# A change to a kernel

A Trainium2 kernel in raw Bass. Each change is traced through the code before it is run; then its result is given, and at the end why.

## The kernel

This version passes the check below.

~~~python
from contextlib import ExitStack
import concourse.bass as bass
import numpy as np
from concourse import mybir
F32 = mybir.dt.float32
F32R = mybir.dt.float32r
I32 = mybir.dt.int32
ALU = mybir.AluOpType
ACT = mybir.ActivationFunctionType
AX_X = mybir.AxisListType.X
P = 128
F = 512
FC = F // P
N = 512
T = N // P
M = 20
L = 11
H = 16
DH = F // H
D = 2
H4 = P // DH
HG = H // H4
GD = HG * D
BLK = H4 * M
S = GD * BLK
SH = S // 2
SC = S // P
G2 = HG // 2
GE = FC * G2
LG = 3
WR = 3
NEG = -9000000000000000.0
SCALE = 1.0 / np.sqrt(DH)
def build(nc, B, a, out):
    KV = B * M
    RC = 2 * B
    RQ = RC + 2
    VB_ROWS = (P // M) * M
    v_chunks = [(r, min(VB_ROWS, KV - r)) for r in range(0, KV, VB_ROWS)]
    with ExitStack() as ctx:
        def sb(name, shape, dt=F32, stack=ctx):
            return stack.enter_context(nc.sbuf_tensor(name, shape, dt))
        def sem(name):
            return ctx.enter_context(nc.semaphore(name))
        gen = ctx.enter_context(nc.psum_tensor("gen", [P, 2, 512], F32))
        aff = ctx.enter_context(nc.psum_tensor("aff", [P, 2, 2, 512], F32))
        tp = ctx.enter_context(nc.psum_tensor("tp", [P, 2, 512], F32))
        w1h, w1l = sb("w1h", [P, FC, F], F32R), sb("w1l", [P, FC, F], F32R)
        wq = sb("wq", [P, HG, D, F])
        ident = sb("ident", [P, P])
        pmask = sb("pmask", [P, HG, 2, H4])
        wb = sb("wb", [P, L + 1])
        onehot = sb("onehot", [RQ, B])
        thr = sb("thr", [RQ, 2])
        ones34 = sb("ones34", [P, RQ])
        qb = sb("qb", [RQ, F], F32R)
        qsel = sb("qsel", [RQ, N], F32R)
        bosum = sb("bosum", [P, HG])
        x = [sb(f"x{s}", [P, FC, N]) for s in range(2)]
        bd = sb("bd", [P, GD, 2, H4, M])
        msk = sb("msk", [P, T, D, M, L], I32)
        prod = sb("prod", [P, T, D * M, L])
        vb = sb("vb", [P, T, D, M])
        cond = sb("cond", [P, T, D, M])
        neg = sb("neg", [P, T, D, M])
        bx = sb("bx", [P, T, D, M])
        cb = sb("cb", [P, S])
        khc = sb("khc", [P, 2, GD, M])
        vc = sb("vc", [P, SC, 2, DH])
        mx = sb("mx", [P, T, GD * H4])
        ssum = sb("ssum", [P, T, GD * H4])
        rcp = sb("rcp", [P, T, GD * H4])
        xs = sb("xs", [P, 2, N])
        xh, xl = sb("xh", [P, FC, N], F32R), sb("xl", [P, FC, N], F32R)
        def slots(*held):
            made = {}
            for k in range(max(len(h) for h in held)):
                with ExitStack() as own:
                    for n, h in enumerate(held):
                        name, shape, dt = h[min(k, len(h) - 1)]
                        made.setdefault(name, sb(name if k < len(h) else f"{name}_held{k}", shape, dt, own))
            return made
        weights, feats = [P, FC, D, F], [P, FC, KV]
        pro = slots(
            [("wself", [P, 2, FC, F], F32)],
            [("kvx", feats, F32), ("kvl", feats, F32R)],
            [("qhi", [RQ, F], F32R)],
            [("bqd", [P, GD, GD * H4], F32)],
            [("wkT", weights, F32), ("wkl", weights, F32R)],
            [("wkh", weights, F32R)],
            [("sfkvh", feats, F32R)],
            [("kvq", [RQ, B, M], F32R)],
            [("c4", [GD * H4, B, M], F32)],
            [("q4", [P, FC, RQ], F32)],
            [("woT", weights, F32), ("wol", weights, F32R)],
            [("rows", [1, FC * D * F], F32), ("woh", weights, F32R)],
            [("sfkvl", feats, F32R)],
            [("kvh", feats, F32R)],
            [("bkc", [P, GD], F32)],
            [("bo", [P, D, HG], F32)])
        wkT, wkh, wkl, woT, woh, wol = (pro[n] for n in ("wkT", "wkh", "wkl", "woT", "woh", "wol"))
        kvx, kvh, kvl, kvq, sfkvh, sfkvl = (pro[n] for n in ("kvx", "kvh", "kvl", "kvq", "sfkvh", "sfkvl"))
        qhi, bqd, c4, q4, rows, bkc, bo = (pro[n] for n in ("qhi", "bqd", "c4", "q4", "rows", "bkc", "bo"))
        w1raw, w2T = pro["wself"][:, 0], pro["wself"][:, 1]
        kh = pro["wself"][:].rearrange("p w c f -> p (w c f)")[:, 0:B * GD * M].rearrange("p (b g m) -> p b g m", b=B, g=GD)
        vsb = x[1][:].rearrange("p c n -> p (c n)").rearrange("p (g h t e) -> p g h t e", g=GD, h=H4, t=2)
        sfh, sfl = sb("sfh", [P, FC, N], F32R), sb("sfl", [P, FC, N], F32R)
        sff = [sb("sff0", [P, FC, N])]
        gh, gl = sb("gh", [P, FC, 2, S], F32R), sb("gl", [P, FC, 2, S], F32R)
        z = sb("z", [P, T, S])
        sff.append(sb("sff1", [P, FC, N]))
        wth, wtl = sb("wth", [P, WR, N], F32R), sb("wtl", [P, WR, N], F32R)
        vbh, vbl = sb("vbh", [P, HG, 2, H4, DH], F32R), sb("vbl", [P, HG, 2, H4, DH], F32R)
        kh_dram = nc.dram_tensor("kh_scratch", (P, B * GD * M), F32, kind="Internal").ap()
        c_dram = nc.dram_tensor("c_scratch", (B, S), F32, kind="Internal").ap()
        v_dram = nc.dram_tensor("v_scratch", (B, S, 2 * DH), F32, kind="Internal").ap()
        s_small, s_q4, s_w1, s_w2, s_kvx = sem("small_in"), sem("q4_in"), sem("w1_in"), sem("w2_in"), sem("kvx_in")
        s_wk, s_wo, s_wq = sem("wk_in"), sem("wo_in"), sem("wq_in")
        s_zero, s_w1h, s_w1l, s_kvh, s_kvl = sem("zeroed"), sem("w1_high"), sem("w1_low"), sem("kvx_high"), sem("kvx_low")
        s_wkh, s_wkl, s_woh, s_wol = sem("wk_high"), sem("wk_low"), sem("wo_high"), sem("wo_low")
        s_q, s_qhi, s_qb, s_kvs, s_kvq = sem("q_ready"), sem("q_high"), sem("qb_done"), sem("kv_sums"), sem("kv_sel")
        s_sfk, s_sfkh, s_sfkl = sem("kv_feat"), sem("kv_feat_high"), sem("kv_feat_low")
        s_kp, s_k, s_cp, s_c4 = sem("k_ready"), sem("k_done"), sem("bqk_ready"), sem("bqk_done")
        s_vp, s_vhi, s_vlo, s_bo = sem("v_ready"), sem("v_high_done"), sem("v_low_done"), sem("bout_sum")
        s_cst, s_vst = sem("bqk_stored"), sem("v_stored")
        s_xin = [[sem(f"x{s}_in{c}") for c in range(FC)] for s in range(2)]
        s_out = [sem("out_stored0"), sem("out_stored1")]
        s_mskin, s_khin, s_cin, s_vin = sem("mask_in"), sem("kh_in"), sem("bqk_in"), sem("v_in")
        s_xh, s_xl, s_xl2, s_xs = (sem("x_high_done"), sem("x_low_done"), sem("x_low_done2"),
                                   sem("x_sums"))
        s_rs, s_nz = sem("rowsum_ready"), sem("qsel_done")
        s_sf, s_sff, s_sfl = sem("sf_ready"), sem("sf_full_done"), sem("sf_low_done")
        s_bd = sem("k_blocks_done")
        s_g, s_gh, s_gl = sem("g_ready"), sem("g_high_done"), sem("g_low_done")
        s_aff, s_z, s_mx = sem("scores_ready"), sem("z_done"), sem("max_done")
        s_sub, s_exp, s_sum, s_rcp, s_w = (sem("shifted"), sem("exp_done"), sem("sum_done"),
                                           sem("recip_done"), sem("weights_done"))
        s_tp, s_wth, s_wtl = sem("transposed"), sem("wt_high_done"), sem("wt_low_done")
        s_vb, s_pv, s_u, s_relu, s_y = (sem("v_blocks_done"), sem("attn_ready"), sem("sum_sf_done"),
                                        sem("relu_done"), sem("out_done"))
        s_prod, s_vred, s_cond, s_neg, s_mk, s_bx = (sem("label_prod"), sem("label_sum"), sem("cond_done"),
                                                     sem("neg_done"), sem("label_bias_done"), sem("bias_done"))
        block = ctx.enter_context(nc.Block())
        SMALL = 8
        RS, SF, PV = (1 + 2 * FC, 0), (2 + 2 * FC, 1), (1 + FC, 2 + 3 * FC)
        def bank(use):
            return use % 2
        def g_part(g, f, k):
            return g[:, f].rearrange("p b (g e) -> p g b e", g=HG)[:, 2 * k:2 * k + 2]
        def g_bank(k):
            return aff[:, k, :, 0:SH].rearrange("p g (b e) -> p g b e", b=2)
        def batches(eng, body):
            if B > 2:
                with eng.Fori(0, B // 2 - 1) as i:
                    for par in range(2):
                        body(i * 2 + par, par, i, 2)
            body(B - 2, 0, B // 2 - 1, 1)
            body(B - 1, 1, B // 2 - 1, 0)
        @block.sync
        def _(sp):
            def load_x(b, slot, c):
                sp.dma_start(x[slot][:, c, :], a["x"][bass.ds(b, 1), :, c].rearrange("o p n -> p (o n)")).then_inc(s_xin[slot][c], 16)
            def load_mask(b):
                sp.dma_start(msk[:].rearrange("p t d m l -> p t (d m l)"),
                             a["mask"][bass.ds(b, 1)].rearrange("o t p e -> p (o t) e")).then_inc(s_mskin, 16)
            def load_k(pair):
                sp.dma_start(khc[:].rearrange("p b g m -> p (b g m)"),
                             kh_dram[:, bass.ds(pair * (2 * GD * M), 2 * GD * M)]).then_inc(s_khin, 16)
            def load_c(b):
                sp.dma_start(cb[:], c_dram[bass.ds(b, 1)].to_broadcast([P, S])).then_inc(s_cin, 16)
            def load_v(b):
                sp.dma_start(vc[:].rearrange("p c t g -> p c (t g)"),
                             v_dram[bass.ds(b, 1)].rearrange("o (c p) e -> p (o c) e", p=P)).then_inc(s_vin, 16)
            sp.dma_start(w2T, a["w2T"]).then_inc(s_w2, 16)
            sp.dma_start(q4[:], a["q4"]).then_inc(s_q4, 16)
            sp.dma_start(rows[:, 0:RQ + F], a["rows"]).then_inc(s_q4, 16)
            sp.dma_start(w1raw, a["w1T"]).then_inc(s_w1, 16)
            sp.dma_start(kvx[:], a["kvx"]).then_inc(s_kvx, 16)
            for dst, src in ((thr, "thr"), (ones34, "ones34"), (onehot, "onehot"), (bkc, "bkc"), (bqd, "bqd"), (wb, "wb"),
                             (pmask, "pmask"), (bo, "bo")):
                sp.dma_start(dst[:], a[src]).then_inc(s_small, 16)
            sp.dma_start(wkT[:], a["wkT"]).then_inc(s_wk, 16)
            for c in range(FC):
                load_x(0, 0, c)
            sp.dma_start(woT[:], a["woT"]).then_inc(s_wo, 16)
            sp.dma_start(wq[:], a["wq"]).then_inc(s_wq, 16)
            sp.dma_start(ident[:], a["ident"]).then_inc(s_wq, 16)
            load_mask(0)
            sp.wait_ge(s_k, GD)
            half = B * GD * M // 2
            for s in range(2):
                sp.dma_start(kh_dram[:, s * half:(s + 1) * half],
                             kh.rearrange("p b g m -> p (b g m)")[:, s * half:(s + 1) * half]).then_inc(s_out[s], 16)
            for s in range(2):
                sp.wait_ge(s_out[s], 16)
            load_k(0)
            sp.wait_ge(s_c4, 1)
            sp.dma_start(c_dram.rearrange("b (g m) -> g b m", g=GD * H4), c4[:]).then_inc(s_cst, 16)
            sp.wait_ge(s_cst, 16)
            load_c(0)
            v_rows = v_dram.rearrange("b (i m) e -> b m i e", m=M)
            for c, (r, nr) in enumerate(v_chunks):
                sp.wait_ge(s_vlo, D * (c + 1))
                for i in range(nr // M):
                    sp.dma_start(v_rows[r // M + i], vsb[i * M:(i + 1) * M].rearrange("p g h t e -> p (g h) (t e)")).then_inc(s_vst, 16)
            sp.wait_ge(s_mk, 1)
            load_mask(1)
            sp.wait_ge(s_vst, 16 * B)
            for c in range(FC):
                load_x(1, 1, c)
            load_v(0)
            def batch(b, slot, i, ahead):
                if ahead == 2 and slot == 0:
                    sp.wait_ge(s_bd, i + 1)
                    load_k(i + 1)
                if ahead >= 1:
                    sp.wait_ge(s_bx, b * T + T)
                    load_c(b + 1)
                if ahead >= 2:
                    sp.wait_ge(s_mk, b + 2)
                    load_mask(b + 2)
                if ahead >= 1:
                    sp.wait_ge(s_vb, b + 1)
                    load_v(b + 1)
                for j in range(HG):
                    sp.wait_ge(s_y, b * HG + (j + 1))
                    sp.dma_start(out[bass.ds(b, 1), :, j].rearrange("o p n -> p (o n)"), sff[slot][:, j, :]).then_inc(s_out[slot], 16)
                    if ahead >= 2:
                        load_x(b + 2, slot, j)
                if ahead < 2:
                    sp.wait_ge(s_out[slot], i * (16 * HG) + 16 * HG + 16)
            batches(sp, batch)
        @block.tensor
        def _(pe):
            def query():
                pe.wait_ge(s_q4, 32)
                pe.wait_ge(s_w2, 16)
                for c in range(FC):
                    nc.tensor.matmul(gen[0:RQ, 0, :], q4[:, c, :], w2T[:, c, :], start=(c == 0), stop=False)
                nc.tensor.matmul(gen[0:RQ, 0, :], rows[:, 0:RQ], rows[:, RQ:RQ + F], start=False, stop=True).then_inc(s_q, 1)
            def key_self_feat():
                pe.wait_ge(s_small, 16 * SMALL)
                pe.wait_ge(s_kvx, 16)
                for c in range(FC):
                    mm = nc.tensor.matmul(gen[0:RQ, 1, 0:KV], ones34[:], kvx[:, c, :], start=(c == 0), stop=(c == FC - 1))
                mm.then_inc(s_kvs, 1)
                pe.wait_ge(s_kvl, 1)
                for f in range(FC):
                    cols = slice(f * P, (f + 1) * P)
                    for c in range(FC):
                        if f == 0:
                            pe.wait_ge(s_w1l, c + 1)
                        parts(aff[:, f // 2, f % 2, 0:KV], (w1h[:, c, cols], w1l[:, c, cols]), (kvh[:, c, :], kvl[:, c, :]), c == 0, False)
                pe.wait_ge(s_qb, 1)
                pe.wait_ge(s_kvq, 1)
                for f in range(FC):
                    nc.tensor.matmul(aff[:, f // 2, f % 2, 0:KV], qb[:, f * P:(f + 1) * P], kvq[:].rearrange("r b m -> r (b m)"),
                                     start=False, stop=True).then_inc(s_sfk, 1)
            def keys():
                pe.wait_ge(s_sfkl, FC)
                for g in range(GD):
                    if g >= 2:
                        pe.wait_ge(s_k, g - 1)
                    cols = slice((g // D) * P, (g // D + 1) * P)
                    for c in range(FC):
                        if g == 0:
                            pe.wait_ge(s_wkl, c + 1)
                        mm = parts(gen[:, g % 2, 0:KV], (wkh[:, c, g % D, cols], wkl[:, c, g % D, cols]),
                                   (sfkvh[:, c, :], sfkvl[:, c, :]), c == 0, c == FC - 1)
                    mm.then_inc(s_kp, 1)
                pe.wait_ge(s_k, GD)
                for g in range(GD):
                    mm = nc.tensor.matmul(aff[0:GD * H4, 0, 0, 0:KV].rearrange("h (b m) -> h b m", m=M), bqd[:, g, :], kh[:, :, g, :],
                                          start=(g == 0), stop=(g == GD - 1))
                mm.then_inc(s_cp, 1)
            def values(c):
                r, nr = v_chunks[c]
                for d in range(D):
                    n = c * D + d
                    if n >= 2:
                        pe.wait_ge(s_vlo, n - 1)
                    for f in range(FC):
                        if n == 0:
                            pe.wait_ge(s_wol, f + 1)
                        mm = parts(tp[0:nr, d, :], (sfkvh[:, f, r:r + nr], sfkvl[:, f, r:r + nr]), (woh[:, f, d, :], wol[:, f, d, :]),
                                   f == 0, f == FC - 1)
                    mm.then_inc(s_vp, 1)
            def parts(acc, lhs, rhs, first, last):
                (lh, ll), (rh, rl) = lhs, rhs
                nc.tensor.matmul(acc, lh, rh, start=first, stop=False)
                nc.tensor.matmul(acc, lh, rl, start=False, stop=False)
                return nc.tensor.matmul(acc, ll, rh, start=False, stop=last)
            def row_sums(n, odd):
                pe.wait_ge(s_xs, n * 2 + 2)
                nc.tensor.matmul(gen[0:RQ, bank(RS[odd]), :], ones34[:], xs[:, 0, :], start=True, stop=True).then_inc(s_rs, 1)
            def self_feat(n, odd, f):
                if f >= 2:
                    pe.wait_ge(s_sfl, n * FC + (f - 1))
                if f == 1:
                    pe.wait_ge(s_nz, n + 1)
                acc = gen[:, bank(SF[odd] + f), :]
                cols = slice(f * P, (f + 1) * P)
                for c in range(FC):
                    if f == 0:
                        if c < FC // 2:
                            pe.wait_ge(s_xl, n * (FC // 2) + (c + 1))
                        else:
                            pe.wait_ge(s_xl2, n * (FC // 2) + (c - FC // 2 + 1))
                    parts(acc, (w1h[:, c, cols], w1l[:, c, cols]), (xh[:, c, :], xl[:, c, :]), c == 0, False)
                if f == 0:
                    pe.wait_ge(s_nz, n + 1)
                nc.tensor.matmul(acc, qb[:, cols], qsel[:], start=False, stop=True).then_inc(s_sf, 1)
            def key_products(pair, f, first=False):
                if f == 0:
                    pe.wait_ge(s_bd, pair + 1)
                    if not first:
                        pe.wait_ge(s_z, pair * (2 * T))
                for hg in range(HG):
                    if f > 0 and hg % 2 == 0:
                        pe.wait_ge(s_gl, pair * GE + (f - 1) * G2 + (hg // 2 + 1))
                    for d in range(D):
                        mm = nc.tensor.matmul(aff[:, hg // 2, hg % 2, 0:SH].rearrange("p (b d e) -> p b d e", b=2, d=D)[:, :, d],
                                              wq[:, hg, d, f * P:(f + 1) * P], bd[:, hg * D + d].rearrange("p b h m -> p b (h m)"),
                                              start=True, stop=True)
                    if hg % 2 == 1:
                        mm.then_inc(s_g, 1)
            def scores(b, slot, pair, tiles):
                pe.wait_ge(s_sfl, b * FC + FC)
                pe.wait_ge(s_gl, pair * GE + GE)
                for t in tiles:
                    if t >= 2:
                        pe.wait_ge(s_z, b * T + (t - 1))
                    for f in range(FC):
                        sh, sl = sfh[:, f, t * P:(t + 1) * P], sfl[:, f, t * P:(t + 1) * P]
                        for i, (s, g) in enumerate(((sh, gh), (sh, gl), (sl, gh))):
                            for half in range(2):
                                mm = nc.tensor.matmul(aff[:, t % 2, half, 0:SH], s, g[:, f, slot, half * SH:(half + 1) * SH],
                                                      start=(f == 0 and i == 0), stop=(f == FC - 1 and i == 2))
                    mm.then_inc(s_aff, 1)
            def transposes(b, slot, c):
                if c == 0:
                    pe.wait_ge(s_w, b * T + T)
                if c >= 2:
                    pe.wait_ge(s_wtl, b * SC + (c - 1))
                for t in range(T):
                    mm = nc.tensor.transpose(tp[:, (slot * SC + c) % 2, t * P:(t + 1) * P], z[:, t, c * P:(c + 1) * P], ident[:])
                mm.then_inc(s_tp, 1)
            def attend(b, slot, j, ahead):
                if j == 0:
                    pe.wait_ge(s_vb, b + 1)
                if j < 2 and ahead >= 1:
                    pe.wait_ge(s_sfl, (b + 1) * FC + (FC - 1 + j))
                if j >= 2:
                    pe.wait_ge(s_u, b * HG + (j - 1))
                pe.wait_ge(s_wtl, b * SC + (j + 2))
                for k in range(2):
                    mm = parts(gen[:, bank(PV[slot] + j), :],
                               (vbh[:, j, k].rearrange("p h g -> p (h g)"), vbl[:, j, k].rearrange("p h g -> p (h g)")),
                               (wth[:, (j + k) % WR, :], wtl[:, (j + k) % WR, :]), k == 0, k == 1)
                mm.then_inc(s_pv, 1)
            query()
            key_self_feat()
            keys()
            values(0)
            pe.wait_ge(s_wq, 32)
            row_sums(0, 0)
            self_feat(0, 0, 0)
            self_feat(0, 0, 1)
            values(1)
            self_feat(0, 0, 2)
            key_products(0, 0, True)
            key_products(0, 1, True)
            for c in range(2, len(v_chunks)):
                values(c)
            self_feat(0, 0, 3)
            key_products(0, 2, True)
            key_products(0, 3, True)
            def batch(b, slot, i, ahead):
                n, odd = b + 1, 1 - slot
                next_g = ahead >= 1 and slot == 1
                scores(b, slot, i, range(T - 1))
                if ahead >= 1:
                    row_sums(n, odd)
                scores(b, slot, i, range(T - 1, T))
                if ahead >= 1:
                    for f in range(FC - 1):
                        self_feat(n, odd, f)
                if next_g:
                    key_products(i + 1, 0)
                transposes(b, slot, 0)
                transposes(b, slot, 1)
                if ahead >= 1:
                    self_feat(n, odd, FC - 1)
                if next_g:
                    key_products(i + 1, 1)
                transposes(b, slot, 2)
                transposes(b, slot, 3)
                for j in range(HG):
                    attend(b, slot, j, ahead)
                    if next_g and j < 2:
                        key_products(i + 1, j + 2)
                    if j + 4 < SC:
                        transposes(b, slot, j + 4)
            batches(pe, batch)
        @block.scalar
        def _(act):
            def x_high(n, slot, i, c):
                act.wait_ge(s_xin[slot][c], i * 16 + 16)
                nc.scalar.activation(xh[:, c, :], x[slot][:, c, :], ACT.Copy).then_inc(s_xh, 1)
            def labels(n, some):
                for l in some:
                    last = nc.scalar.activation(prod[:, :, :, l], msk[:, :, :, :, l].rearrange("p t d m -> p t (d m)"), ACT.Copy, scale=wb[:, l:l + 1])
                last.then_inc(s_prod, 1)
            def evict_sf(n, slot, f):
                act.wait_ge(s_sf, n * FC + (f + 1))
                src = gen[:, bank(SF[slot] + f), :]
                nc.scalar.activation(sfh[:, f, :], src, ACT.Copy)
                nc.scalar.activation(sff[slot][:, f, :], src, ACT.Identity, bias=bosum[:, f:f + 1]).then_inc(s_sff, 1)
            def k_blocks(pair):
                act.wait_ge(s_khin, pair * 16 + 16)
                for h in range(H4):
                    r = slice(h * DH, (h + 1) * DH)
                    last = nc.scalar.activation(bd[r, :, :, h, :], khc[r].rearrange("p b g m -> p g b m"), ACT.Copy)
                last.then_inc(s_bd, 1)
            def evict_g(pair, f):
                for k in range(G2):
                    act.wait_ge(s_g, pair * GE + f * G2 + (k + 1))
                    nc.scalar.activation(g_part(gh, f, k), g_bank(k), ACT.Copy).then_inc(s_gh, 1)
            def evict_wt(b, slot, c):
                act.wait_ge(s_tp, b * SC + (c + 1))
                if c >= WR:
                    act.wait_ge(s_pv, b * HG + (c - WR + 1))
                nc.scalar.activation(wth[:, c % WR, :], tp[:, (slot * SC + c) % 2, :], ACT.Copy).then_inc(s_wth, 1)
            def relu(b, slot, j):
                act.wait_ge(s_u, b * HG + (j + 1))
                nc.scalar.activation(sff[slot][:, j, :], sff[slot][:, j, :], ACT.Relu).then_inc(s_relu, 1)
            def value_high(c):
                r, nr = v_chunks[c]
                for d in range(D):
                    act.wait_ge(s_vp, c * D + d + 1)
                    if c > 0 and d == 0:
                        act.wait_ge(s_vst, 16 * (r // M))
                    vv = vsb[0:nr].rearrange("p (g d) h t e -> p d g h t e", d=D)
                    for g in range(HG):
                        hi = nc.scalar.activation(vv[:, d, g, :, 0, :].bitcast(F32R),
                                                  tp[0:nr, d, g * P:(g + 1) * P].rearrange("p (h e) -> p h e", h=H4), ACT.Copy)
                    hi.then_inc(s_vhi, 1)
            act.wait_ge(s_w1, 16)
            for c in range(FC):
                nc.scalar.activation(w1h[:, c], w1raw[:, c], ACT.Copy).then_inc(s_w1h, 1)
            act.wait_ge(s_kvx, 16)
            nc.scalar.activation(kvh[:], kvx[:], ACT.Copy).then_inc(s_kvh, 1)
            act.wait_ge(s_wk, 16)
            for c in range(FC):
                nc.scalar.activation(wkh[:, c], wkT[:, c], ACT.Copy).then_inc(s_wkh, 1)
            for f in range(FC):
                act.wait_ge(s_sfk, f + 1)
                nc.scalar.activation(sfkvh[:, f, :], aff[:, f // 2, f % 2, 0:KV], ACT.Copy).then_inc(s_sfkh, 1)
            for c in range(FC):
                x_high(0, 0, 0, c)
            act.wait_ge(s_wo, 16)
            for c in range(FC):
                nc.scalar.activation(woh[:, c], woT[:, c], ACT.Copy).then_inc(s_woh, 1)
            act.wait_ge(s_cp, 1)
            nc.scalar.activation(c4[:].rearrange("h b m -> h (b m)"), aff[0:GD * H4, 0, 0, 0:KV], ACT.Copy).then_inc(s_c4, 1)
            value_high(0)
            act.wait_ge(s_zero, 1)
            k_blocks(0)
            act.wait_ge(s_mskin, 16)
            for g in range(LG):
                labels(0, range(g, L, LG))
            act.wait_ge(s_bo, 1)
            for s in range(2):
                act.wait_ge(s_out[s], 16)
            evict_sf(0, 0, 0)
            evict_sf(0, 0, 1)
            value_high(1)
            evict_sf(0, 0, 2)
            evict_g(0, 0)
            evict_g(0, 1)
            for c in range(2, len(v_chunks)):
                value_high(c)
            evict_sf(0, 0, 3)
            evict_g(0, 2)
            evict_g(0, 3)
            def batch(b, slot, i, ahead):
                n, other = b + 1, 1 - slot
                if ahead >= 1:
                    act.wait_ge(s_sf, b * FC + FC)
                    for c in range(FC):
                        x_high(n, other, i + slot, c)
                for t in range(T):
                    if ahead >= 1 and t == T - 1:
                        act.wait_ge(s_out[other], (i + slot) * (16 * HG) + 16)
                        evict_sf(n, other, 0)
                    act.wait_ge(s_sub, b * T + (t + 1))
                    nc.scalar.activation(z[:, t, :], z[:, t, :], ACT.Exp).then_inc(s_exp, 1)
                    if ahead >= 1 and t < LG:
                        if t == 0:
                            act.wait_ge(s_mskin, n * 16 + 16)
                            act.wait_ge(s_vred, b * D + D)
                        labels(n, range(t, L, LG))
                if ahead >= 1:
                    evict_sf(n, other, 1)
                    if slot == 1:
                        k_blocks(i + 1)
                    evict_sf(n, other, 2)
                next_g = ahead >= 1 and slot == 1
                if next_g:
                    evict_g(i + 1, 0)
                evict_wt(b, slot, 0)
                evict_wt(b, slot, 1)
                if ahead >= 1:
                    evict_sf(n, other, FC - 1)
                if next_g:
                    evict_g(i + 1, 1)
                evict_wt(b, slot, 2)
                for j in range(HG):
                    if j + WR < SC:
                        evict_wt(b, slot, j + WR)
                    if next_g and j < 2:
                        evict_g(i + 1, j + 2)
                    relu(b, slot, j)
            batches(act, batch)
        @block.vector
        def _(dve):
            def select(n, slot):
                dve.wait_ge(s_rs, n + 1)
                nc.vector.tensor_scalar(qsel[:], gen[0:RQ, bank(RS[slot]), :], thr[:, 0:1], onehot[:, bass.ds(n, 1)],
                                        ALU.not_equal, ALU.mult).then_inc(s_nz, 1)
            def x_low(n, slot):
                for c in range(FC // 2, FC):
                    dve.wait_ge(s_xh, n * FC + (c + 1))
                    nc.vector.tensor_tensor(xl[:, c, :], x[slot][:, c, :], xh[:, c, :].bitcast(F32), ALU.subtract).then_inc(s_xl2, 1)
            def x_sums(n, slot):
                dve.wait_ge(s_xh, n * FC + FC)
                nc.vector.tensor_tensor(xs[:], x[slot][:, 0:2], x[slot][:, 2:4], ALU.add).then_inc(s_xs, 1)
                dve.wait_ge(s_xs, n * 2 + 1)
                nc.vector.tensor_tensor(xs[:, 0], xs[:, 0], xs[:, 1], ALU.add).then_inc(s_xs, 1)
            def sf_low(n, slot, f):
                dve.wait_ge(s_sff, n * FC + (f + 1))
                nc.vector.tensor_tensor(sfl[:, f, :], gen[:, bank(SF[slot] + f), :], sfh[:, f, :].bitcast(F32),
                                        ALU.subtract).then_inc(s_sfl, 1)
            def g_low(pair, f):
                for k in range(G2):
                    dve.wait_ge(s_gh, pair * GE + f * G2 + (k + 1))
                    nc.vector.tensor_tensor(g_part(gl, f, k), g_bank(k), g_part(gh, f, k).bitcast(F32), ALU.subtract).then_inc(s_gl, 1)
            def wt_low(b, slot, c):
                dve.wait_ge(s_wth, b * SC + (c + 1))
                nc.vector.tensor_tensor(wtl[:, c % WR, :], tp[:, (slot * SC + c) % 2, :], wth[:, c % WR, :].bitcast(F32),
                                        ALU.subtract).then_inc(s_wtl, 1)
            def add_sf(b, slot, j):
                dve.wait_ge(s_pv, b * HG + (j + 1))
                nc.vector.tensor_tensor(sff[slot][:, j, :], gen[:, bank(PV[slot] + j), :], sff[slot][:, j, :],
                                        ALU.add).then_inc(s_u, 1)
            def label_sum(n, d):
                if d == 0:
                    dve.wait_ge(s_prod, n * LG + LG)
                nc.vector.tensor_reduce(vb[:, :, d, :], prod[:, :, d * M:(d + 1) * M], AX_X, ALU.add).then_inc(s_vred, 1)
            def label_mask(n):
                dve.wait_ge(s_mskin, n * 16 + 16)
                nc.vector.tensor_reduce(cond[:], msk[:], AX_X, ALU.add).then_inc(s_cond, 1)
                dve.wait_ge(s_cond, n + 1)
                nc.vector.tensor_scalar(neg[:], cond[:], 0.0, NEG, ALU.is_le, ALU.mult).then_inc(s_neg, 1)
            def label_bias(n):
                dve.wait_ge(s_vred, n * D + D)
                dve.wait_ge(s_neg, n + 1)
                nc.vector.scalar_tensor_tensor(bx[:], vb[:], wb[:, L:L + 1], neg[:], ALU.add, ALU.add).then_inc(s_mk, 1)
            def shift(b, t):
                dve.wait_ge(s_aff, b * T + (t + 1))
                dve.wait_ge(s_bx, b * T + (t + 1))
                zt = z[:, t, :].rearrange("p (s e) -> p s e", s=2)
                nc.vector.tensor_tensor(zt, aff[:, t % 2, :, 0:SH], zt, ALU.add).then_inc(s_z, 1)
                dve.wait_ge(s_z, b * T + (t + 1))
                nc.vector.tensor_reduce(mx[:, t, :], z[:, t, :].rearrange("p (g m) -> p g m", m=M), AX_X, ALU.max).then_inc(s_mx, 1)
            def total(b, t):
                dve.wait_ge(s_exp, b * T + (t + 1))
                nc.vector.tensor_reduce(ssum[:, t, :], z[:, t, :].rearrange("p (g m) -> p g m", m=M), AX_X, ALU.add).then_inc(s_sum, 1)
                dve.wait_ge(s_sum, b * T + (t + 1))
                nc.vector.reciprocal(rcp[:, t, :], ssum[:, t, :]).then_inc(s_rcp, 1)
            def value_low(c):
                r, nr = v_chunks[c]
                for d in range(D):
                    dve.wait_ge(s_vhi, c * D + d + 1)
                    vv = vsb[0:nr].rearrange("p (g d) h t e -> p d g h t e", d=D)
                    for g in range(HG):
                        lo = nc.vector.tensor_tensor(vv[:, d, g, :, 1, :], tp[0:nr, d, g * P:(g + 1) * P].rearrange("p (h e) -> p h e", h=H4),
                                                     vv[:, d, g, :, 0, :], ALU.subtract)
                    lo.then_inc(s_vlo, 1)
            def key(g):
                dve.wait_ge(s_kp, g + 1)
                nc.vector.tensor_scalar(kh[:, :, g, :], gen[:, g % 2, 0:KV].rearrange("p (b m) -> p b m", m=M), bkc[:, g:g + 1], float(SCALE),
                                        ALU.add, ALU.mult).then_inc(s_k, 1)
            nc.vector.memset(bd[:], 0.0).then_inc(s_zero, 1)
            for c in range(FC):
                dve.wait_ge(s_w1h, c + 1)
                nc.vector.tensor_tensor(w1l[:, c], w1raw[:, c], w1h[:, c].bitcast(F32), ALU.subtract).then_inc(s_w1l, 1)
            dve.wait_ge(s_kvh, 1)
            dve.wait_ge(s_kvs, 1)
            nc.vector.tensor_tensor(kvl[:], kvx[:], kvh[:].bitcast(F32), ALU.subtract).then_inc(s_kvl, 1)
            dve.wait_ge(s_small, 16 * SMALL)
            dve.wait_ge(s_q, 1)
            nc.vector.tensor_copy(qhi[:], gen[0:RQ, 0, :]).then_inc(s_qhi, 1)
            nc.vector.scalar_tensor_tensor(kvq[:], gen[0:RQ, 1, 0:KV].rearrange("r (b m) -> r b m", m=M), thr[:, 0:1],
                                           onehot[:].unsqueeze(2).to_broadcast([RQ, B, M]), ALU.not_equal, ALU.mult).then_inc(s_kvq, 1)
            dve.wait_ge(s_qhi, 1)
            nc.vector.scalar_tensor_tensor(qb[:], qhi[:].bitcast(F32), thr[:, 1:2], gen[0:RQ, 0, :], ALU.mult, ALU.add).then_inc(s_qb, 1)
            nc.vector.tensor_tensor(bosum[:], bo[:, 0], bo[:, 1], ALU.add).then_inc(s_bo, 1)
            for c in range(FC):
                dve.wait_ge(s_wkh, c + 1)
                nc.vector.tensor_tensor(wkl[:, c], wkT[:, c], wkh[:, c].bitcast(F32), ALU.subtract).then_inc(s_wkl, 1)
            for f in range(FC):
                dve.wait_ge(s_sfkh, f + 1)
                nc.vector.tensor_tensor(sfkvl[:, f, :], aff[:, f // 2, f % 2, 0:KV], sfkvh[:, f, :].bitcast(F32), ALU.subtract).then_inc(s_sfkl, 1)
            for g in range(GD):
                key(g)
                if g >= GD - FC:
                    c = g - (GD - FC)
                    dve.wait_ge(s_woh, c + 1)
                    nc.vector.tensor_tensor(wol[:, c], woT[:, c], woh[:, c].bitcast(F32), ALU.subtract).then_inc(s_wol, 1)
            x_sums(0, 0)
            x_low(0, 0)
            value_low(0)
            select(0, 0)
            sf_low(0, 0, 0)
            sf_low(0, 0, 1)
            value_low(1)
            label_mask(0)
            sf_low(0, 0, 2)
            g_low(0, 0)
            label_sum(0, 0)
            g_low(0, 1)
            label_sum(0, 1)
            label_bias(0)
            for c in range(2, len(v_chunks)):
                value_low(c)
            sf_low(0, 0, 3)
            g_low(0, 2)
            g_low(0, 3)
            def batch(b, slot, i, ahead):
                n, other = b + 1, 1 - slot
                shift(b, 0)
                shift(b, 1)
                if ahead >= 1:
                    x_sums(n, other)
                total(b, 0)
                shift(b, 2)
                if ahead >= 1:
                    x_low(n, other)
                    select(n, other)
                total(b, 1)
                shift(b, 3)
                total(b, 2)
                if ahead >= 1:
                    sf_low(n, other, 0)
                total(b, 3)
                if ahead >= 1:
                    label_mask(n)
                    sf_low(n, other, 1)
                    for d in range(D):
                        label_sum(n, d)
                    label_bias(n)
                    sf_low(n, other, 2)
                next_g = ahead >= 1 and slot == 1
                if next_g:
                    g_low(i + 1, 0)
                wt_low(b, slot, 0)
                wt_low(b, slot, 1)
                if ahead >= 1:
                    sf_low(n, other, FC - 1)
                if next_g:
                    g_low(i + 1, 1)
                wt_low(b, slot, 2)
                for j in range(HG):
                    add_sf(b, slot, j)
                    if j + WR < SC:
                        wt_low(b, slot, j + WR)
                    if next_g and j < 2:
                        g_low(i + 1, j + 2)
            batches(dve, batch)
        @block.gpsimd
        def _(pool):
            def x_low(n, slot, c):
                pool.wait_ge(s_xh, n * FC + (c + 1))
                nc.gpsimd.tensor_tensor(xl[:, c, :], x[slot][:, c, :], xh[:, c, :].bitcast(F32), ALU.subtract).then_inc(s_xl, 1)
            def v_blocks(n):
                pool.wait_ge(s_vin, n * 16 + 16)
                for part, dst in enumerate((vbh, vbl)):
                    for k in range(2):
                        last = nc.gpsimd.tensor_tensor(
                            dst[:, :, k], vc[:, k:k + HG, part, :].unsqueeze(2).to_broadcast([P, HG, H4, DH]),
                            pmask[:, :, k, :].unsqueeze(3).to_broadcast([P, HG, H4, DH]), ALU.mult)
                last.then_inc(s_vb, 1)
            def bias(n, t):
                for d in range(D):
                    last = nc.gpsimd.tensor_tensor(
                        z[:, t, :].rearrange("p (g d h m) -> p g d h m", g=HG, d=D, h=H4)[:, :, d],
                        cb[:].rearrange("p (g d h m) -> p g d h m", g=HG, d=D, h=H4)[:, :, d],
                        bx[:, t, d, :].unsqueeze(1).unsqueeze(1).to_broadcast([P, HG, H4, M]), ALU.add)
                last.then_inc(s_bx, 1)
            def heads(v, t):
                return v[:, t, :].unsqueeze(2).to_broadcast([P, GD * H4, M])
            def zt(t):
                return z[:, t, :].rearrange("p (g m) -> p g m", m=M)
            def sub_max(b, t):
                pool.wait_ge(s_mx, b * T + (t + 1))
                nc.gpsimd.tensor_tensor(zt(t), zt(t), heads(mx, t), ALU.subtract).then_inc(s_sub, 1)
            def normalise(b, t):
                pool.wait_ge(s_rcp, b * T + (t + 1))
                nc.gpsimd.tensor_tensor(zt(t), zt(t), heads(rcp, t), ALU.mult).then_inc(s_w, 1)
            pool.wait_ge(s_small, 16 * SMALL)
            for c in range(FC // 2):
                x_low(0, 0, c)
            pool.wait_ge(s_mk, 1)
            pool.wait_ge(s_cin, 16)
            pool.wait_ge(s_vp, D * len(v_chunks))
            bias(0, 0)
            bias(0, 1)
            def batch(b, slot, i, ahead):
                n = b + 1
                if ahead >= 1:
                    x_low(n, 1 - slot, 0)
                sub_max(b, 0)
                bias(b, 2)
                if ahead >= 1:
                    x_low(n, 1 - slot, 1)
                sub_max(b, 1)
                bias(b, 3)
                normalise(b, 0)
                sub_max(b, 2)
                normalise(b, 1)
                sub_max(b, 3)
                normalise(b, 2)
                normalise(b, 3)
                v_blocks(b)
                for j in range(HG):
                    pool.wait_ge(s_relu, b * HG + (j + 1))
                    nc.gpsimd.tensor_tensor(sff[slot][:, j, :], sff[slot][:, j, :], x[slot][:, j, :], ALU.add).then_inc(s_y, 1)
                    if ahead >= 1 and j % 2 == 1:
                        if j == 1:
                            pool.wait_ge(s_mk, n + 1)
                            pool.wait_ge(s_cin, n * 16 + 16)
                            pool.wait_ge(s_tp, b * SC + SC)
                        bias(n, j // 2)
            batches(pool, batch)
def kernel(x, cond_1024, mask_BxSxSx11_ik0, L0_cond_W_self, L0_cond_b_self, L0_cond_w_bias, L0_cond_b_bias,
           L0_cond_Wq, L0_cond_bq, L0_cond_Wk, L0_cond_bk, L0_cond_Wout, L0_cond_bout):
    import concourse.bacc as bacc
    from concourse.bass_utils import run_bass_kernel_spmd
    f32 = np.float32
    B = x.shape[0]
    x, q, adj = np.asarray(x), np.asarray(cond_1024), np.asarray(mask_BxSxSx11_ik0)
    Ws, Wq, Wk, Wo = (np.asarray(v) for v in (L0_cond_W_self, L0_cond_Wq, L0_cond_Wk, L0_cond_Wout))
    bq, bk, bo, bs = (np.asarray(v) for v in (L0_cond_bq, L0_cond_bk, L0_cond_bout, L0_cond_b_self))
    wbias, bbias = np.asarray(L0_cond_w_bias), np.asarray(L0_cond_b_bias)
    RQ = 2 * B + 2
    def chunked(wT):
        return np.ascontiguousarray(wT.reshape(FC, P, *wT.shape[1:]).swapaxes(0, 1))
    ins = {}
    ins["x"] = np.ascontiguousarray(x.reshape(B, N, FC, P).transpose(0, 3, 2, 1))
    edges = np.stack([adj[:, :, :M, :], adj[:, :M].transpose(0, 2, 1, 3)], axis=2)
    ins["mask"] = np.ascontiguousarray(edges.reshape(B, T, P, D * M * L))
    ins["w1T"] = chunked(Ws[:, :F].T)
    ins["w2T"] = chunked(Ws[:, F:].T)
    ins["wq"] = np.ascontiguousarray(Wq.reshape(D, HG, P, F).transpose(2, 1, 0, 3))
    ins["wkT"] = chunked(Wk.transpose(2, 0, 1))
    ins["woT"] = chunked(Wo.reshape(D, F, F).transpose(2, 0, 1))
    q4 = np.zeros((F, RQ), f32)
    q4[:, :B] = q.T
    q4[:, B:2 * B] = q.T
    ins["q4"] = chunked(q4)
    ind = np.zeros(RQ, f32)
    ind[2 * B:] = 1
    ins["rows"] = np.concatenate([ind, bs])[None]
    ins["bo"] = np.ascontiguousarray(bo.reshape(D, HG, P).transpose(2, 0, 1))
    ins["kvx"] = np.ascontiguousarray(x[:, :M].reshape(B * M, FC, P).transpose(2, 1, 0))
    ins["bkc"] = np.ascontiguousarray(bk.reshape(D, HG, P).transpose(2, 1, 0).reshape(P, GD))
    bqd = np.zeros((H4, DH, HG, D, HG, D, H4), f32)
    for hg, d, h in np.ndindex(HG, D, H4):
        bqd[h, :, hg, d, hg, d, h] = bq.reshape(D, HG, H4, DH)[d, hg, h]
    ins["bqd"] = bqd.reshape(P, GD, GD * H4)
    ins["wb"] = np.ascontiguousarray(np.broadcast_to(np.concatenate([wbias, bbias.reshape(1)]), (P, L + 1)))
    ins["ident"] = np.eye(P, dtype=f32)
    r = np.arange(RQ)
    onehot = ((r[:, None] % B == np.arange(B)) | (r[:, None] >= 2 * B)).astype(f32)
    ins["onehot"] = onehot
    ins["thr"] = np.stack([(r >= 2 * B), -((r >= B) & (r != 2 * B)).astype(f32)], axis=1).astype(f32)
    ins["ones34"] = np.ascontiguousarray(np.broadcast_to((r < 2 * B).astype(f32), (P, RQ)))
    p, j, k, h = np.ogrid[:P, :HG, :2, :H4]
    row = (j + k) * P + p
    ins["pmask"] = ((row // (D * BLK) == j) & (row // M % H4 == h)).astype(f32)
    nc = bacc.Bacc("TRN2", target_bir_lowering=False, num_devices=1)
    aps = {}
    for name, v in ins.items():
        aps[name] = nc.dram_tensor(f"in_{name}", v.shape, mybir.dt.from_np(v.dtype), kind="ExternalInput").ap()
    out = nc.dram_tensor("out_y", (B, P, FC, N), F32, kind="ExternalOutput").ap()
    build(nc, B, aps, out)
    res = run_bass_kernel_spmd(nc, [{f"in_{n}": v for n, v in ins.items()}], core_ids=[0])
    y = res.results[0]["out_y"]
    return np.ascontiguousarray(y.transpose(0, 3, 2, 1).reshape(B, N, F))
~~~

## The check

Each version is built for the chip and then run in the instruction-level simulator with its race detector on. The run must end, and the outputs must be finite and agree with the reference within bounds. A version can fail by a data race, a semaphore race, a deadlock, NaN or inf, wrong values, a read of memory that it has not written, or a refusal by the build. The simulator fills memory that was never written with NaN and refuses most reads of bytes that still belong to an earlier tile.

## Change 1, to the kernel above

~~~diff
--- before.py
+++ after.py
@@ -28,7 +28,7 @@
 G2 = HG // 2
 GE = FC * G2
 LG = 3
-WR = 3
+WR = 4
 NEG = -9000000000000000.0
 SCALE = 1.0 / np.sqrt(DH)
 def build(nc, B, a, out):
@@ -324,13 +324,15 @@
                                               start=True, stop=True)
                     if hg % 2 == 1:
                         mm.then_inc(s_g, 1)
-            def scores(b, slot, pair, tiles):
+            def scores(b, slot, pair, ahead):
                 pe.wait_ge(s_sfl, b * FC + FC)
                 pe.wait_ge(s_gl, pair * GE + GE)
-                for t in tiles:
+                for t in range(T):
                     if t >= 2:
                         pe.wait_ge(s_z, b * T + (t - 1))
                     for f in range(FC):
+                        if ahead >= 1 and t == T - 1 and f == FC // 2:
+                            row_sums(b + 1, 1 - slot)
                         sh, sl = sfh[:, f, t * P:(t + 1) * P], sfl[:, f, t * P:(t + 1) * P]
                         for i, (s, g) in enumerate(((sh, gh), (sh, gl), (sl, gh))):
                             for half in range(2):
@@ -378,10 +380,7 @@
             def batch(b, slot, i, ahead):
                 n, odd = b + 1, 1 - slot
                 next_g = ahead >= 1 and slot == 1
-                scores(b, slot, i, range(T - 1))
-                if ahead >= 1:
-                    row_sums(n, odd)
-                scores(b, slot, i, range(T - 1, T))
+                scores(b, slot, i, ahead)
                 if ahead >= 1:
                     for f in range(FC - 1):
                         self_feat(n, odd, f)
@@ -657,9 +656,7 @@
                 if ahead >= 1:
                     label_mask(n)
                     sf_low(n, other, 1)
-                    for d in range(D):
-                        label_sum(n, d)
-                    label_bias(n)
+                    label_sum(n, 0)
                     sf_low(n, other, 2)
                 next_g = ahead >= 1 and slot == 1
                 if next_g:
@@ -667,6 +664,8 @@
                 wt_low(b, slot, 0)
                 wt_low(b, slot, 1)
                 if ahead >= 1:
+                    label_sum(n, 1)
+                    label_bias(n)
                     sf_low(n, other, FC - 1)
                 if next_g:
                     g_low(i + 1, 1)
~~~

### Trace

1. The diff, hunk by hunk.
   - `WR = 3` becomes 4. This touches the shapes of `wth` and `wtl`, the index `c % WR` in `evict_wt`/`wt_low`, `(j + k) % WR` in `attend`, the guard `if c >= WR` with its `s_pv` threshold, and both `j + WR < SC` loops.
   - `scores` takes `ahead`, runs all four tiles, and issues `row_sums(b + 1, 1 - slot)` inside tile 3 before `f == 2`. This touches `gen` bank `RS[odd]`, an open `aff` group, `s_xs` and `s_rs`.
   - PE `batch` makes one `scores` call.
   - DVE `batch` keeps `label_sum(n, 0)` in place. `label_sum(n, 1)` and `label_bias(n)` move after `wt_low(b, slot, 1)`. This touches `vb`, `prod`, `bx`, `s_vred` and `s_mk`.

2. Sizes. `ones34` and the `RQ` rows suggest B = 16, so RQ = 34 and KV = 320. The constants give S = 640, SC = 5, HG = 4, T = 4. Bytes per partition:
   - Up to `bosum`: 16384 + 16384 + 512 + 128 + 48 + 64 + 8 + 136 + 2048 + 2048 + 16 = 37776.
   - `x` 16384, `bd` 5120, `msk` and `prod` 14080, the four label tiles 2560, `cb` 2560, `khc` 1280, `vc` 1280, `mx`/`ssum`/`rcp` 1536, `xs` 4096, `xh`/`xl` 16384. Running total: 103056.
   - `sfh`/`sfl` 16384, `sff0` 8192, `gh`/`gl` 40960, `z` 10240, `sff1` 8192. Running total: 187024.
   - `wth`/`wtl` are now 8192 each, giving 203408, and `vbh`/`vbl` add 8192, giving 211600.

   The Trainium skill's SBUF page leaves about 208 KiB, 212992 bytes. The prologue's own peak is 103056 + 108640 = 211696, already above 211600, so space is not exceeded.

3. Do the shifted tiles land on live prologue data? `wth` is 187024–195216, over `woh`. `wtl` is 195216–203408, over `woh` and the start of `sfkvl`. `vbh` is 203408–207504 and `vbl` is 207504–211600, over `sfkvl` (201392–206512) and `kvh` (206512–211632). `bkc` and `bo` start at 211632 and stay clear. `v_blocks(0)` waits on `s_vin`, and `load_v(0)` is issued after `sp.wait_ge(s_vst, 16 * B)`. That follows every `s_vlo`, hence every `values` matmul and the earlier reads of `kvh`. `wth` is written after `s_tp`, raised by PE after `values`. The new overlaps are ordered.

4. Ring reuse. Chunk 4 goes to slot 0, last read by `attend` j = 0 with k = 0. `evict_wt` for c = 4 waits `s_pv >= b*4 + 1`, which is exactly that attend. In the next batch, chunk 0 overwrites slot 0 after `s_tp`. That increment comes from a PE transpose issued after the previous attend 3, and matmuls complete in program order. The slot arithmetic itself is sound.

5. Which chunks are actually evicted? ACT `batch` calls `evict_wt(b, slot, 0)`, then 1, then 2, then runs the loop:
   `if j + WR < SC: evict_wt(b, slot, j + WR)`.
   - With the old value 3: j = 0 gives chunk 3 and j = 1 gives chunk 4.
   - With 4: j = 0 gives chunk 4, and j = 1 gives 5, which is not below 5.

   Chunk 3 is named by neither the explicit calls nor the loop. DVE has the same form: `wt_low` 0, 1, 2, then only chunk 4 at j = 0. No hunk adds a call for chunk 3. PE still transposes all five: 0 to 3 explicitly and 4 through `if j + 4 < SC`.

6. Follow batch 0 through the semaphores.
   - ACT evicts chunks 0, 1, 2, so `s_wth` = 3. DVE lowers them, so `s_wtl` = 3.
   - PE `transposes` 3 needs `s_wtl >= 2`; it issues and `s_tp` = 4. `attend(0)` needs `s_wtl >= 2` and gives `s_pv` = 1. `transposes` 4 needs `s_wtl >= 3`, so `s_tp` = 5.
   - ACT at j = 0: `evict_wt` c = 4 needs `s_tp >= 5` and `s_pv >= 1`. Both hold, so `s_wth` = 4. Then `relu(0)` waits `s_u >= 1`.
   - DVE at j = 0: `add_sf(0)` runs and `s_u` = 1. Next, `wt_low` c = 4 does `dve.wait_ge(s_wth, b * SC + (c + 1))`, which is `s_wth >= 5`. The count is 4.
   - ACT passes `relu(0)` and stops at `relu(1)` on `s_u >= 2`. That comes from DVE's `add_sf(1)`, behind the blocked `wt_low`.
   - PE issues `attend(1)`, needing `s_wtl >= 3`, then `attend(2)` needs `s_wtl >= 4`. The count stays 3.

   Could another increment arrive? `s_wth` is raised only in `evict_wt`, and ACT's next such call lies in batch 1, behind `relu(1)`. The cycle is ACT on `s_u`, DVE on `s_wth`, with PE stuck on `s_wtl`. It does not depend on timing.

7. Does anything fail before that point? `row_sums(1, 1)` uses `bank(RS[1])` = bank 0 of `gen`. Its previous contents, self features f = 2, were read before `s_sfl >= 4`, which `scores` awaits. The open group is in `aff[:, 1]`, a different bank, so `start=True` there clears no bit of the group. Its wait `s_xs >= 4` is met by `x_sums`, issued after `shift(0, 1)`, which needs only tiles 0 and 1. `select` on `s_rs` precedes `shift(0, 3)`, and PE reaches `row_sums` without needing it. No cycle arises here.

8. The moved label work. `label_bias(1)` writes `bx` after `shift(0, 3)`, which waited for `s_bx >= 4`, so Pool's reads are done. `label_sum(1, 1)` still precedes it, and its `s_vred >= 4` can be met. ACT's next `labels` waits for both sums. The delayed `s_mk` gates `load_mask(2)` and `bias(1, 0)`; neither is needed by `wt_low` 0 or 1, whose source is `s_tp` through ACT. This reordering closes cleanly.

9. Weighing. Space, overlays, the embedded row sums and the label move hold. The widened ring skips chunk 3 on both evicting engines while every threshold still counts five chunks per batch. The expected first failure is a stall in batch 0, with DVE waiting for `s_wth` 5 against a count of 4, on every schedule.

Verdict before the run: it deadlocks (chance of passing: 2 in 100).

### Result

The version deadlocked.

~~~text
DeadlockException: Deadlock detected!
simulate(): machine quiescent with 25 timeline(s) still parked — deadlock:
  core 0 I-1853: parked on SemWait { wait: SyncWait { sync_type: semaphore, id: 175, ant_name: Some("sum_sf_done"), wait_mode: sem_ge_reg, wait_value: None, wait_reg: Some("Activation_tmp_1787") }, receive_overhead_ns: 8 }
  core 0 I-2349: parked on SemWait { wait: SyncWait { sync_type: semaphore, id: 171, ant_name: Some("wt_high_done"), wait_mode: sem_ge_reg, wait_value: None, wait_reg: Some("DVE_tmp_2346") }, receive_overhead_ns: 7 }
  core 0 I-2719: parked on SemWait { wait: SyncWait { sync_type: semaphore, id: 176, ant_name: Some("relu_done"), wait_mode: sem_ge_reg, wait_value: None, wait_reg: Some("Pool_tmp_2685") }, receive_overhead_ns: 35 }
  core 0 I-2908: parked on SemWait { wait: SyncWait { sync_type: semaphore, id: 177, ant_name: Some("out_done"), wait_mode: sem_ge_reg, wait_value: None, wait_reg: Some("SP_tmp_165") }, receive_overhead_ns: 0 }
[cut]
~~~

## Trying a fix

Steps 5 and 6 found this fault: DVE parks on `wt_high_done` and Activation on `sum_sf_done`, with wait values only in registers. Pool's `relu_done` and SP's `out_done` follow downstream; the list is cut. Chunk 3 needs explicit calls to `evict_wt` and `wt_low`, keeping `WR = 4`.

~~~diff
--- before.py
+++ after.py
@@ -515,4 +515,5 @@
                     evict_g(i + 1, 1)
                 evict_wt(b, slot, 2)
+                evict_wt(b, slot, 3)
                 for j in range(HG):
                     if j + WR < SC:
@@ -671,4 +672,5 @@
                     g_low(i + 1, 1)
                 wt_low(b, slot, 2)
+                wt_low(b, slot, 3)
                 for j in range(HG):
                     add_sf(b, slot, j)
~~~

Both engines then handle chunks 0 to 4 once each, so `s_wth` and `s_wtl` gain five per batch. `transposes` 3 needs only `s_wtl` 2 within the batch and precedes `attend` 0, so the early calls wait on nothing behind them. Slot 3 was last read before that transpose. Chunk 4 still waits for `attend` 0. The remaining risk is a hidden race in the enlarged ring or its overlays; the byte total is unchanged. Chance of passing: 93 in 100.

The patched version passed the check.

The run confirms that all five chunks pass through both engines with `WR = 4`; the patched version was not run on a chip. The patch cures the fault and keeps the whole change. DVE now lowers chunk 3 ahead of `add_sf(0)`. The explicit calls and `j + WR < SC` still have to agree if `WR` changes again, while PE's `j + 4 < SC` is a literal. No run tested a hunk alone.

## Why change 1 failed

The rule comes from the code: a wait is met only if enough increments are reachable, so each counted chunk needs a call that raises its semaphore. `WR` was both the ring depth in `c % WR` and the first chunk of the loops. At 3 it matched the three explicit calls, and that match protected these lines. A chip would stall too: the Trainium skill's "Debugging Trainium Hangs" page names unsatisfiable semaphore waits as a cause.

The trace in hindsight. The forecast of the trace was right. Step 5 decided it by listing the chunks that the calls and loops name, and step 6 followed the counts; both hold. Recounted at B = 16, `vbl` ends at 211600 bytes and the prologue at 211696. B = 16 in step 2 was inferred from names, since no input shape is printed. The patched version keeps the depth of 4, the `row_sums` inside tile 3 and the moved label work, and passes, so the findings of steps 2, 3, 4, 7 and 8 that these parts are sound are borne out together in the simulator. The batch number is likely 0; the message prints registers, not values.

To carry over. When a ring-depth constant changes, find its uses that are not ring indices, and list by hand which chunks the explicit calls plus the loop still cover on each engine against the counts its waits expect.
